# A change to a kernel

A Trainium2 kernel in Tile. Each change is traced through the code before it is run; then its result is given, and at the end why.

## The kernel

This version passes the check below.

~~~python
import math
from contextlib import ExitStack
import concourse.bass as bass
import concourse.tile as tile
from concourse import mybir
from concourse.masks import make_identity
from concourse._compat import with_exitstack
F32 = mybir.dt.float32
AF = mybir.ActivationFunctionType
ALU = mybir.AluOpType
AX = mybir.AxisListType
PSUM = bass.MemoryType.PSUM
P = 128
EPS = 1e-5
@with_exitstack
def tile_perceiver_layer(
    ctx: ExitStack,
    tc: tile.TileContext,
    x: bass.AP,
    context: bass.AP,
    wqT: bass.AP,
    bq: bass.AP,
    wk: bass.AP,
    bk: bass.AP,
    wvT: bass.AP,
    bv: bass.AP,
    woT: bass.AP,
    bo: bass.AP,
    wlT: bass.AP,
    wrT: bass.AP,
    att_l: bass.AP,
    att_r: bass.AP,
    wfT: bass.AP,
    ln_gamma: bass.AP,
    ln_beta: bass.AP,
    router_wT: bass.AP,
    router_b: bass.AP,
    w1: bass.AP,
    b1: bass.AP,
    w2: bass.AP,
    b2: bass.AP,
    out: bass.AP,
):
    nc = tc.nc
    B, T, D = x.shape
    S = context.shape[1]
    NT = B * T
    NTT = NT // P
    ND = D // P
    H = 8
    HD = D // H
    E = b2.shape[0]
    NP1 = w1.shape[1]
    NP2 = w2.shape[1]
    SB = 512
    NSB = -(-S // SB)
    SCALE = 1.0 / math.sqrt(D / 16)
    xf = x.flatten_outer_dims()
    outf = out.flatten_outer_dims()
    const = ctx.enter_context(tc.tile_pool(name="const", bufs=1))
    small = ctx.enter_context(tc.tile_pool(name="small", bufs=2))
    ident = const.tile([P, P], F32, name="ident")
    make_identity(nc, ident)
    eps = const.tile([P, 1], F32, name="eps")
    nc.vector.memset(eps, EPS)
    xs = [const.tile([P, D], F32, name=f"xs{t}") for t in range(NTT)]
    def load_x(t):
        nc.sync.dma_start(out=xs[t], in_=xf[t * P : (t + 1) * P, :])
    def load_cols(src, name):
        t = const.tile([P, src.shape[1]], F32, name=name)
        nc.gpsimd.dma_start(out=t, in_=src)
        return t
    def load_rows(src, name, pool=const):
        t = pool.tile([P, src.shape[0]], F32, name=name)
        nc.gpsimd.dma_start(out=t, in_=src.partition_broadcast(P))
        return t
    bq_sb = load_cols(bq, "bq_sb")
    bk_sb = load_cols(bk, "bk_sb")
    bv_sb = load_cols(bv, "bv_sb")
    b1_sb = load_cols(b1, "b1_sb")
    attl_sb = load_rows(att_l, "attl_sb")
    attr_sb = load_rows(att_r, "attr_sb")
    rb_sb = load_rows(router_b, "rb_sb")
    b2_sb = const.tile([E, D], F32, name="b2_sb")
    nc.gpsimd.dma_start(out=b2_sb, in_=b2)
    rw_sb = const.tile([P, ND, E], F32, name="rw_sb")
    nc.gpsimd.dma_start(out=rw_sb, in_=router_wT)
    same = const.tile([P, P], F32, name="same")
    nc.gpsimd.memset(same, 0.0)
    for i in range(P // T):
        nc.gpsimd.memset(same[i * T : (i + 1) * T, i * T : (i + 1) * T], 1.0)
    stacked = const.tile([P, T], F32, name="stacked")
    nc.vector.tensor_tensor(stacked, ident[:, 0:T], ident[:, T : 2 * T], ALU.add)
    before = const.tile([P, E, E], F32, name="before")
    nc.gpsimd.memset(before, 0.0)
    for e in range(1, E):
        nc.gpsimd.memset(before[:, e, 0:e], 1.0)
    b1_rows = const.tile([P, b1.shape[1] // P, P], F32, name="b1_rows")
    tri = const.tile([P, P], F32, name="tri")
    nc.gpsimd.memset(tri, 1.0)
    nc.gpsimd.affine_select(
        out=tri, in_=tri, pattern=[[1, P]], compare_op=ALU.is_gt, fill=0.0, base=0,
        channel_multiplier=-1,
    )
    ones = const.tile([P, P], F32, name="ones")
    nc.gpsimd.memset(ones, 1.0)
    first = const.tile([P, E], F32, name="first")
    for e in range(E):
        nc.gpsimd.memset(first[:, e : e + 1], float(e * NT))
    masks = const.tile([P, NTT, E], F32, name="masks")
    place = const.tile([P, NTT, 2], mybir.dt.int32, name="place")
    weight = const.tile([P, NTT, 2], F32, name="weight")
    counts = const.tile([1, E], mybir.dt.int32, name="counts")
    scatters = []
    dram = ctx.enter_context(tc.tile_pool(name="dram", bufs=1, space=bass.MemoryType.DRAM))
    sorted_x = dram.tile([E * NT, D], F32, name="sorted_x")
    sorted_y = dram.tile([E * NT, D], F32, name="sorted_y")
    NPAN = NP1 + NP2
    PAN = w1.shape[4]
    EARLY, LATE = 9, 8
    panels = {}
    def load_panel(n):
        e, i = divmod(n, NPAN)
        t = (early[0] if n % (EARLY + LATE) < EARLY else late).tile([P, PAN], F32, tag="panel", name="panel")
        src = w1[e, i, :, 0, :] if i < NP1 else w2[e, i - NP1].rearrange("p c d -> p (c d)")
        nc.sync.dma_start(out=t, in_=src)
        panels[n] = t
    def layernorm(dst, src):
        mean, rstd = moments(src)
        nc.vector.tensor_scalar(dst, src, mean, rstd, ALU.subtract, ALU.mult)
    def moments(src):
        stats = small.tile([P, 6], F32, tag="stats", name="stats")
        mv = small.tile([P, 2], F32, tag="mv", name="mv")
        rstd = small.tile([P, 1], F32, tag="rstd", name="rstd")
        nc.vector.bn_stats(out=stats, in_=src)
        nc.vector.bn_aggr(out=mv, in_=stats)
        nc.scalar.activation(rstd, mv[:, 1:2], AF.Sqrt, bias=eps)
        nc.vector.reciprocal(rstd, rstd)
        return mv[:, 0:1], rstd
    with ExitStack() as attn:
        wide_const = attn.enter_context(tc.tile_pool(name="wide_const", bufs=1))
        wpool = attn.enter_context(tc.tile_pool(name="wpool", bufs=5))
        tok = attn.enter_context(tc.tile_pool(name="tok", bufs=2))
        wide = attn.enter_context(tc.tile_pool(name="wide", bufs=1))
        ps = attn.enter_context(tc.tile_pool(name="ps", bufs=1, space=PSUM))
        cross = ExitStack()
        cpool = cross.enter_context(tc.tile_pool(name="cpool", bufs=8, side="right"))
        tpool = cross.enter_context(tc.tile_pool(name="tpool", bufs=2, side="right"))
        issued = []
        def in_line(ins):
            if issued:
                tc.add_manual_dep(
                    ins.ins,
                    issued[-1].ins.name,
                    mybir.DependencyInfo(
                        mybir.DependencyClass.NoSync, mybir.DependencyReason.DATA
                    ),
                    reason="TensorE's program",
                )
            issued.append(ins)
        clock = [0.0]
        def transpose(out, in_, identity):
            in_line(nc.tensor.transpose(out, in_, identity))
            clock[0] += 0.13
        def matmul(out, lhsT, rhs, **flags):
            in_line(nc.tensor.matmul(out, lhsT, rhs, **flags))
            columns = math.prod(out.shape[1:])
            clock[0] += max(0.12, columns * (1.8e-3 if out.shape[0] > T else 1.0e-3))
        def load_weight(src):
            t = wpool.tile([P, ND, D], F32, tag="w", name="w")
            nc.sync.dma_start(out=t, in_=src.rearrange("(k p) e -> p k e", p=P))
            return t
        def bank(t, shape, use, name):
            if t < NTT - 1 or not cross_done:
                tag, bufs = {"turn": ("tr", 1), "few": ("s", 1)}.get(use, ("mm", 2))
            else:
                tag, bufs = {"turn": ("ctr", 2), "few": ("csc", 1), "left": ("ctr", 2)}.get(use, ("av", 1))
            return ps.tile(shape, F32, tag=tag, name=name, bufs=bufs)
        def buffers(t):
            return wide if t < NTT - 1 or not cross_done else beside[0]
        def pair(t):
            return 2 if buffers(t) is wide else 1
        cross_done, beside = [], []
        def turned(t, src):
            tr = bank(t, [P, ND, P], "turn", "tr")
            for k in range(ND):
                transpose(tr[:, k, :], src[:, k * P : (k + 1) * P], ident)
            dst = buffers(t).tile([P, ND, P], F32, tag="hT", name="hT", bufs=pair(t))
            nc.vector.tensor_copy(dst, tr)
            return dst
        def project_T(t, w, src):
            mm = bank(t, [P, ND, P], "", "mm")
            for m in range(ND):
                for k in range(ND):
                    matmul(
                        mm[:, m, :],
                        w[:, k, m * P : (m + 1) * P],
                        src[:, k, :],
                        start=(k == 0),
                        stop=(k == ND - 1),
                    )
            return mm
        def project(t, w, src, use=""):
            mm = bank(t, [P, D], use, "mm")
            for k in range(ND):
                matmul(mm, src[:, k, :], w[:, k, :], start=(k == 0), stop=(k == ND - 1))
            return mm
        def add_bias(dst, mm, bias):
            for m in range(ND):
                nc.scalar.activation(dst[:, m, :], mm[:, m, :], AF.Identity, bias=bias[:, m : m + 1])
        qks, qbs = {}, {}
        def queries(t):
            xn = wide.tile([P, D], F32, tag="xr", name="xn", bufs=2)
            layernorm(xn, xs[t])
            hT = turned(t, xn)
            yield 0.8
            qT = wide.tile([P, ND, P], F32, tag="vT", name="qT")
            add_bias(qT, project_T(t, wq_sb, hT), bq_sb)
            yield 0.8
            qks[t] = tok.tile([P, ND, P], F32, tag="qk", name="qk", bufs=NTT)
            nc.vector.tensor_copy(qks[t], project_T(t, wk_sb, qT))
            qb_ps = bank(t, [P, 1], "few", "qb_ps")
            for k in range(ND):
                matmul(qb_ps, qT[:, k, :], bk_sb[:, k : k + 1], start=(k == 0), stop=(k == ND - 1))
            qbs[t] = small.tile([P, 1], F32, tag="qb", name="qb", bufs=NTT)
            nc.vector.tensor_scalar(qbs[t], qb_ps, SCALE, None, ALU.mult)
        cs, scs, mxs = {}, {}, {}
        def load_context(t, j):
            n = min(SB, S - j * SB)
            for i in range(2):
                src = context[2 * t + i, j * SB : j * SB + n, :]
                if n == SB:
                    c = cpool.tile([P, SB // P, D], F32, tag="c", name="c")
                    nc.sync.dma_start(out=c, in_=src.rearrange("(c p) d -> p c d", p=P))
                else:
                    assert n <= P
                    c = cpool.tile([P, 1, D], F32, tag="cl", name="cl", bufs=2)
                    nc.sync.dma_start(out=c[:n, 0, :], in_=src)
                cs[t, j, i] = c
        def scores(t, lag):
            waiting = []
            for j in range(NSB):
                n = min(SB, S - j * SB)
                if j == 0:
                    scs[t] = tpool.tile([P, S], F32, tag="sc", name="sc")
                    mxs[t] = small.tile([P, NSB], F32, tag="mx", name="mx")
                held_ps = []
                def product(j, n, held_ps, k, cT):
                    if not held_ps:
                        held_ps.append(ps.tile([P, SB], F32, tag="csc", name="sc_ps"))
                    sc_ps = held_ps[0]
                    for i in range(2):
                        matmul(
                            sc_ps[i * T : (i + 1) * T, :n],
                            qks[t][:, k, i * T : (i + 1) * T],
                            cT[i],
                            start=(k == 0),
                            stop=(k == ND - 1),
                        )
                    if k == ND - 1:
                        blk = scs[t][:, j * SB : j * SB + n]
                        nc.scalar.activation(blk, sc_ps[:, :n], AF.Identity, bias=qbs[t], scale=SCALE)
                        nc.vector.tensor_reduce(mxs[t][:, j : j + 1], blk, AX.X, ALU.max)
                def copy(i, dst, tr):
                    if i:
                        nc.scalar.copy(dst, tr)
                    else:
                        nc.vector.tensor_copy(dst, tr)
                for k in range(ND if n == SB else 1):
                    if n == SB:
                        cT = tpool.tile([P, 2, SB], F32, tag="cT", name="cT", bufs=4)
                    else:
                        cT = tpool.tile([P, 2, ND, n], F32, tag="cT", name="cT", bufs=4)
                    for i in range(2):
                        if n == SB:
                            tr = ps.tile([P, SB], F32, tag="ctr", name="ctr", bufs=2)
                            for c in range(SB // P):
                                transpose(
                                    tr[:, c * P : (c + 1) * P],
                                    cs[t, j, i][:, c, k * P : (k + 1) * P],
                                    ident,
                                )
                            copy(i, cT[:, i, :], tr)
                        else:
                            tr = ps.tile([P, ND, n], F32, tag="ctr", name="ctr", bufs=2)
                            for k in range(ND):
                                transpose(
                                    tr[:, k, :],
                                    cs[t, j, i][:n, 0, k * P : (k + 1) * P],
                                    ident[:n, :n],
                                )
                            copy(i, cT[:, i], tr)
                        yield 0.0
                    if n == SB:
                        waiting.append(
                            lambda j=j, n=n, h=held_ps, k=k, cT=cT: product(
                                j, n, h, k, [cT[:, 0, :], cT[:, 1, :]]
                            )
                        )
                    else:
                        def products(j=j, n=n, h=held_ps, cT=cT):
                            for k in range(ND):
                                product(j, n, h, k, [cT[:, 0, k, :], cT[:, 1, k, :]])
                        waiting.append(products)
                    if len(waiting) > lag:
                        waiting.pop(0)()
                        yield 0.0
            while waiting:
                waiting.pop(0)()
                yield 0.0
        def average(t):
            nmax = small.tile([P, 1], F32, tag="nmax", name="nmax")
            nc.vector.tensor_reduce(nmax, mxs[t], AX.X, ALU.max, negate=True)
            ssum = small.tile([P, 1], F32, tag="ssum", name="ssum")
            nc.scalar.activation(scs[t], scs[t], AF.Exp, bias=nmax, accum_out=ssum)
            rsum = small.tile([P, 1], F32, tag="rsum", name="rsum")
            nc.vector.reciprocal(rsum, ssum)
            yield 5.0
            av = ps.tile([P, D], F32, tag="av", name="av")
            pTs = {}
            for j in range(NSB + 1):
                if j < NSB:
                    n = min(SB, S - j * SB)
                    w = min(P, n)
                    nch = -(-n // P)
                    tr = ps.tile([P, SB // P, P], F32, tag="ctr", name="ptr", bufs=2)
                    for c in range(nch):
                        s0 = j * SB + c * P
                        transpose(tr[:w, c, :], scs[t][:, s0 : s0 + w], ident)
                    pT = tpool.tile([P, SB // P, P], F32, tag="pT", name="pT")
                    nc.vector.tensor_copy(pT[:w, :nch, :], tr[:w, :nch, :])
                    pTs[j] = pT, w, nch
                    yield 1.0 if j == 0 else 0.0
                if j > 0:
                    pT, w, nch = pTs[j - 1]
                    for c in range(nch):
                        for i in range(2):
                            matmul(
                                av[i * T : (i + 1) * T, :],
                                pT[:w, c, i * T : (i + 1) * T],
                                cs[t, j - 1, i][:w, c, :],
                                start=(j == 1 and c == 0),
                                stop=(j == NSB and c == nch - 1),
                            )
                        yield 0.0
            avgs[t] = tok.tile([P, D], F32, tag="avg", name="avg")
            nc.vector.tensor_scalar(avgs[t], av, rsum, None, ALU.mult)
        avgs = {}
        def clear(rows_of, avg):
            zeros = wide.tile([P, D], F32, tag="y", name="zeros")
            nc.vector.tensor_tensor(zeros, avg, avg, ALU.is_lt)
            for e in range(E):
                nc.gpsimd.dma_start(
                    out=rows_of[e * NT : (e + 1) * NT, :].rearrange("(j p) d -> p j d", p=P),
                    in_=zeros.unsqueeze(1).to_broadcast([P, NTT, D]),
                )
        def mix(t):
            yield 1.0
            hT = turned(t, avgs[t])
            yield 1.0
            vT = buffers(t).tile([P, ND, P], F32, tag="vT", name="vT")
            add_bias(vT, project_T(t, wv_sb, hT), bv_sb)
            nc.gpsimd.tensor_tensor(xs[t], xs[t], bo_sb, ALU.add)
            yield 1.0
            nc.vector.tensor_tensor(xs[t], project(t, wo_sb, vT), xs[t], ALU.add)
        def clear_probs(pool):
            pr = pool.tile([P, H, P], F32, name="probs", tag="probs")
            nc.gpsimd.memset(pr, 0.0)
            return pr
        def half_score(pool, dst, f, att):
            lk = pool.tile([P, H, HD], F32, tag="lk", name="lk", bufs=2)
            nc.vector.scalar_tensor_tensor(lk, f, 0.01, f, ALU.mult, ALU.max)
            nc.vector.tensor_tensor(lk, lk, att.unsqueeze(1).to_broadcast([P, H, HD]), ALU.mult)
            nc.vector.tensor_reduce(dst, lk, AX.X, ALU.add)
        def per_head(a):
            return a.unsqueeze(2).to_broadcast([a.shape[0], H, T])
        def attend(t):
            wide = buffers(t)
            pr = probs[t == NTT - 1]
            hs = wide.tile([P, D], F32, tag="hs", name="hs")
            layernorm(hs, xs[t])
            yield 4.5
            hT = turned(t, hs)
            yield 1.0
            fr = wide.tile([P, H, HD], F32, tag="fr", name="fr")
            fl = wide.tile([P, H, HD], F32, tag="fl", name="fl")
            nc.scalar.copy(fr.rearrange("p h d -> p (h d)"), project(t, wr_sb, hT))
            nc.scalar.copy(fl.rearrange("p h d -> p (h d)"), project(t, weights[0], hT, "left"))
            sl = small.tile([P, H], F32, tag="sl", name="sl")
            sr = small.tile([P, H], F32, tag="sr", name="sr")
            half_score(wide, sr, fr, attr_sb)
            dg = wide.tile([P, H, T], F32, tag="lk", name="dg", bufs=2)
            nc.vector.tensor_tensor(
                dg, stacked.unsqueeze(1).to_broadcast([P, H, T]), per_head(sr), ALU.mult
            )
            srb = bank(t, [P, H, T], "few", "srb")
            matmul(srb, same, dg, start=True, stop=True)
            half_score(wide, sl, fl, attl_sb)
            score = wide.tile([P, H, T], F32, tag="fl", name="score")
            nc.vector.tensor_tensor(score, srb, per_head(sl), ALU.add)
            mx = small.tile([P, H], F32, tag="mxh", name="mxh")
            nc.vector.tensor_reduce(mx, score, AX.X, ALU.max)
            nc.vector.tensor_tensor(score, score, per_head(mx), ALU.subtract)
            nc.scalar.activation(score, score, AF.Exp)
            ssum = small.tile([P, H], F32, tag="sumh", name="sumh")
            nc.vector.tensor_reduce(ssum, score, AX.X, ALU.add)
            nc.vector.reciprocal(ssum, ssum)
            for i in range(P // T):
                r = slice(i * T, (i + 1) * T)
                nc.vector.tensor_tensor(
                    pr[r, :, i * T : (i + 1) * T], score[r], per_head(ssum[r, :]), ALU.mult
                )
            yield 10.0
            prT = wide.tile([P, H, P], F32, tag="prT", name="prT")
            for g in range(2):
                tr = bank(t, [P, H // 2, P], "left", "pr_ps")
                for c in range(H // 2):
                    transpose(tr[:, c, :], pr[:, g * (H // 2) + c, :], ident)
                nc.scalar.copy(prT[:, g * (H // 2) : (g + 1) * (H // 2), :], tr)
            yield 0.7
            sa_ps = bank(t, [P, ND, P], "", "sa_ps")
            for h in range(H):
                r = (h % 2) * HD
                matmul(sa_ps[r : r + HD, h // 2, :], fr[:, h, :], prT[:, h, :], start=True, stop=True)
            saT = wide.tile([P, ND, P], F32, tag="vT", name="saT")
            nc.scalar.copy(saT, sa_ps)
            yield 1.0
            nc.gpsimd.tensor_tensor(xs[t], xs[t], beta_sb, ALU.add)
            y = wide.tile([P, D], F32, tag="y", name="y")
            nc.vector.tensor_tensor(y, project(t, weights[1], saT), hs, ALU.add)
            mean, rstd = moments(y)
            nc.vector.scalar_tensor_tensor(y, y, mean, gamma_sb, ALU.subtract, ALU.mult)
            nc.vector.scalar_tensor_tensor(xs[t], y, rstd, xs[t], ALU.mult, ALU.add)
        masked = []
        def route(t):
            xn = buffers(t).tile([P, D], F32, tag="xr", name="xr", bufs=pair(t))
            layernorm(xn, xs[t])
            yield 7.5
            rT = turned(t, xn)
            yield 1.0
            lg_ps = bank(t, [P, E], "few", "lg_ps")
            for k in range(ND):
                matmul(lg_ps, rT[:, k, :], rw_sb[:, k, :], start=(k == 0), stop=(k == ND - 1))
            lg = small.tile([P, E], F32, tag="lg", name="lg")
            nc.vector.tensor_tensor(lg, lg_ps, rb_sb, ALU.add)
            full = [P, E, E]
            above = small.tile(full, F32, tag="above", name="above", bufs=1)
            equal = small.tile(full, F32, tag="equal", name="equal", bufs=1)
            other = lg.unsqueeze(1).to_broadcast(full)
            mine = lg.unsqueeze(2).to_broadcast(full)
            nc.vector.tensor_tensor(above, other, mine, ALU.is_gt)
            nc.vector.tensor_tensor(equal, other, mine, ALU.is_equal)
            nc.vector.tensor_tensor(equal, equal, before, ALU.mult)
            nc.vector.tensor_tensor(above, above, equal, ALU.add)
            rank = small.tile([P, E], F32, tag="rank", name="rank")
            nc.vector.tensor_reduce(rank, above, AX.X, ALU.add)
            nc.vector.tensor_scalar(masks[:, t, :], rank, 1.5, None, ALU.is_lt)
            masked.append(t)
            yield 2.0
            while len(masked) < t:
                yield 0.5
            pos = bank(t, [P, E], "few", "pos")
            for u in range(t + 1):
                matmul(
                    pos, tri if u == t else ones, masks[:, u, :], start=(u == 0), stop=(u == t)
                )
            picks = small.tile([P, 2, E], F32, tag="picks", name="picks")
            nc.vector.tensor_scalar(picks[:, 0, :], rank, 0.5, None, ALU.is_lt)
            nc.vector.tensor_scalar(picks[:, 1, :], rank, 1.0, None, ALU.is_equal)
            top = small.tile([P, 1], F32, tag="top", name="top")
            nc.vector.tensor_reduce(top, lg, AX.X, ALU.max, negate=True)
            told = small.tile([P, 2, E], F32, tag="told", name="told")
            nc.scalar.activation(told[:, 1, :], lg, AF.Exp, bias=top)
            nc.vector.tensor_tensor(told[:, 1, :], told[:, 1, :], masks[:, t, :], ALU.mult)
            norm = small.tile([P, 1], F32, tag="norm", name="norm")
            nc.vector.tensor_reduce(norm, told[:, 1, :], AX.X, ALU.add)
            nc.vector.reciprocal(norm, norm)
            nc.vector.tensor_scalar(told[:, 1, :], told[:, 1, :], norm, None, ALU.mult)
            nc.vector.tensor_tensor(told[:, 0, :], pos, first, ALU.add)
            both = small.tile([P, 2, 2, E], F32, tag="both", name="both", bufs=2)
            nc.vector.tensor_tensor(
                both,
                picks.unsqueeze(2).to_broadcast([P, 2, 2, E]),
                told.unsqueeze(1).to_broadcast([P, 2, 2, E]),
                ALU.mult,
            )
            found = small.tile([P, 2, 2], F32, tag="found", name="found")
            nc.vector.tensor_reduce(found, both, AX.X, ALU.add)
            nc.vector.tensor_copy(place[:, t, :], found[:, :, 0])
            nc.vector.tensor_copy(weight[:, t, :], found[:, :, 1])
            for c in range(2):
                scatter = nc.gpsimd.indirect_dma_start(
                    out=sorted_x,
                    out_offset=bass.IndirectOffsetOnAxis(ap=place[:, t, c : c + 1], axis=0),
                    in_=xn,
                    in_offset=None,
                )
                for other in scatters:
                    tc.declare_no_dep(scatter.ins, other.ins, reason="no two tokens share a row")
                scatters.append(scatter)
            yield 2.0
            tg = bank(t, [E, P], "turn", "tg")
            transpose(tg, told[:, 1, :], ident)
            gT = small.tile([E, P], F32, tag="gT", name="gT", bufs=2)
            nc.scalar.copy(gT, tg)
            yield 0.8
            mm = bank(t, [P, D], "", "mm")
            matmul(mm, gT, b2_sb, start=True, stop=True)
            nc.vector.tensor_tensor(xs[t], mm, xs[t], ALU.add)
        def hidden_bias_rows():
            for i in range(b1.shape[1] // P):
                tr = bank(0, [P, P], "turn", "tr")
                transpose(tr, b1_sb[:, i * P : (i + 1) * P], ident)
                nc.vector.tensor_copy(b1_rows[:, i, :], tr)
                yield 0.5
        bo_sb = load_rows(bo, "bo_sb", wide_const)
        gamma_sb = load_rows(ln_gamma, "gamma_sb", wide_const)
        beta_sb = load_rows(ln_beta, "beta_sb", wide_const)
        def run(*stages):
            stages = [[s, 0.0] for s in stages]
            while stages:
                at = next((s for s in stages if s[1] <= clock[0]), None)
                if at is None:
                    at = min(stages, key=lambda s: s[1])
                    clock[0] = max(clock[0], at[1])
                wait = next(at[0], None)
                if wait is None:
                    stages.remove(at)
                else:
                    at[1] = clock[0] + wait
        def some(steps, us):
            until = clock[0] + us
            while clock[0] < until:
                next(steps)
        def one_after(*stages):
            for stage in stages:
                yield from stage
        averaged, through = [], []
        def crossing(first):
            for t in range(NTT):
                yield from first if t == 0 else scores(t, 1)
                yield from average(t)
                averaged.append(t)
                if t < 2:
                    clear([sorted_x, sorted_y][t], avgs[t])
                for j in range(1, NSB):
                    if t + 1 < NTT:
                        load_context(t + 1, j)
                if t + 2 < NTT:
                    load_context(t + 2, 0)
            cross.close()
            early.append(ctx.enter_context(tc.tile_pool(name="early", bufs=EARLY, side="right")))
            beside.append(attn.enter_context(tc.tile_pool(name="beside", bufs=1, side="right")))
            cross_done.append(True)
            for n in range(EARLY):
                load_panel(n)
            probs.append(clear_probs(beside[0]))
        def rest_of(tiles):
            for t in tiles:
                while t not in averaged or (len(through) < t if t < NTT - 1 else not cross_done):
                    yield 0.5
                yield from one_after(mix(t), attend(t), route(t))
                through.append(t)
        early = []
        probs = [clear_probs(wide_const)]
        load_x(0)
        load_context(0, 0)
        wq_sb = load_weight(wqT)
        load_x(1)
        wk_sb = load_weight(wk)
        load_context(0, 1)
        load_x(2)
        load_x(3)
        for j in range(2, NSB):
            load_context(0, j)
        wv_sb = load_weight(wvT)
        wo_sb = load_weight(woT)
        wr_sb = load_weight(wrT)
        load_context(1, 0)
        opening = scores(0, 3)
        some(opening, 4.0)
        run(queries(0))
        cross_steps = crossing(opening)
        def others():
            yield from one_after(queries(1), queries(2), queries(3), hidden_bias_rows())
            weights.append(load_weight(wlT))
            weights.append(load_weight(wfT))
            yield from rest_of([0, 1])
        weights = []
        run(others(), cross_steps, rest_of([2]), rest_of([3]))
        cnt = ps.tile([1, E], F32, tag="s", name="cnt")
        for t in range(NTT):
            matmul(cnt, ones[:, 0:1], masks[:, t, :], start=(t == 0), stop=(t == NTT - 1))
        nc.vector.tensor_copy(counts, cnt)
    with ExitStack() as ffn:
        late = ffn.enter_context(tc.tile_pool(name="late", bufs=LATE))
        rows = ffn.enter_context(tc.tile_pool(name="rows", bufs=6))
        cols = ffn.enter_context(tc.tile_pool(name="cols", bufs=2))
        gpool = ffn.enter_context(tc.tile_pool(name="gpool", bufs=2))
        banks = ffn.enter_context(tc.tile_pool(name="banks", bufs=1, space=PSUM))
        PC = PAN // (2 * ND * P)
        PW = PC * P
        NC1 = NP1 * PC
        NC2 = NC1 // NP2
        NB = NT // P
        engines = [mybir.EngineType.PE, mybir.EngineType.Activation, mybir.EngineType.DVE, mybir.EngineType.Pool]
        def load_rows_of(e, j):
            r = rows.tile([P, D], F32, tag="r", name="r")
            at = e * NT + j * P
            read = nc.gpsimd.dma_start(out=r, in_=sorted_x[at : at + P, :])
            for scatter in scatters:
                tc.add_manual_dep(
                    read.ins,
                    scatter.ins.name,
                    mybir.DependencyInfo(
                        mybir.DependencyClass.Sync, mybir.DependencyReason.DATA
                    ),
                    reason="rows of any tile",
                )
            return r
        def turn(r, tag, after=None):
            tr = banks.tile([P, ND, P], F32, tag="t" + tag[0] + tag[-1], name="t")
            for k in range(ND):
                turning = nc.tensor.transpose(tr[:, k, :], r[:, k * P : (k + 1) * P], ident)
                if after is not None:
                    tc.add_manual_dep(
                        turning.ins,
                        after.ins.name,
                        mybir.DependencyInfo(
                            mybir.DependencyClass.NoSync, mybir.DependencyReason.DATA
                        ),
                        reason="TensorE's program",
                    )
            xT = cols.tile([P, ND, P], F32, tag=tag, name=tag, bufs={"xT": NB - 1, "x0": 2}.get(tag, 1))
            nc.vector.tensor_copy(xT, tr)
            return xT
        def w2_chunk(e, c):
            w = panels[e * NPAN + NP1 + c // NC2].rearrange("p (c d) -> p c d", c=NC2)
            return w[:, c % NC2, :]
        def dense(e, j, xT):
            r = load_rows_of(e, j + 1) if j + 1 < NB else None
            g = gpool.tile([P, NC1, P], F32, tag="g", name="g", bufs=1)
            for n in range(NC1):
                w = panels[e * NPAN + n // PC].rearrange(
                    "p (k h c) -> p k h c", k=ND, h=2
                )
                h = banks.tile([P, 2, P], F32, tag="h", name="h", bufs=2)
                for half in range(2):
                    for k in range(ND):
                        last = nc.tensor.matmul(
                            h[:, half, :],
                            w[:, k, half, (n % PC) * P : (n % PC + 1) * P],
                            xT[:, k, :],
                            start=(k == 0),
                            stop=(k == ND - 1),
                        )
                col = e * 2 * NC1 + n
                nc.scalar.activation(
                    g[:, n, :], h[:, 0, :], AF.Silu, bias=b1_sb[:, col : col + 1]
                )
                nc.vector.scalar_tensor_tensor(
                    g[:, n, :],
                    h[:, 1, :],
                    b1_sb[:, col + NC1 : col + NC1 + 1],
                    g[:, n, :],
                    ALU.add,
                    ALU.mult,
                )
            ahead = turn(r, "xT", last) if j + 1 < NB else None
            o = banks.tile([P, D], F32, tag="o", name="o")
            for n in range(NC1):
                nc.tensor.matmul(
                    o, g[:, n, :], w2_chunk(e, n), start=(n == 0), stop=(n == NC1 - 1)
                )
            y = gpool.tile([P, D], F32, tag="y", name="y")
            nc.scalar.copy(y, o)
            nc.gpsimd.dma_start(out=sorted_y[e * NT + j * P : e * NT + (j + 1) * P, :], in_=y)
            return ahead
        def narrow(e, j, xT):
            s = P // 2
            G = P // s
            M = NP1 // G
            W = D // G
            gT = gpool.tile([P, M, PC, P], F32, tag="gT", name="gT", bufs=1)
            for m in range(M):
                h = banks.tile([P, 2, PC, P], F32, tag="hn", name="hn", bufs=2)
                for k in range(ND):
                    for q in range(G):
                        w = panels[e * NPAN + m * G + q].rearrange("p (k c) -> p k c", k=ND)
                        nc.tensor.matmul(
                            h[q * s : (q + 1) * s].rearrange("p h c d -> p (h c d)"),
                            xT[:, k, :s],
                            w[:, k, :],
                            start=(k == 0),
                            stop=(k == ND - 1),
                        )
                    if k == 0:
                        for half in range(2):
                            for c in range(PC):
                                for q in range(G):
                                    at = e * 2 * NC1 + half * NC1 + (m * G + q) * PC + c
                                    nc.tensor.matmul(
                                        h[q * s : (q + 1) * s, half, c, :],
                                        ident[:, at % P : at % P + 1].to_broadcast([P, s]),
                                        b1_rows[:, at // P, :],
                                        start=False,
                                        stop=False,
                                    )
                gn = gpool.tile([P, PC, P], F32, tag="gn", name="gn")
                nc.scalar.activation(gn, h[:, 0], AF.Silu)
                nc.vector.tensor_tensor(gn, h[:, 1], gn, ALU.mult)
                tr = banks.tile([P, PC, P], F32, tag="tn", name="tn")
                for c in range(PC):
                    nc.tensor.transpose(tr[:, c, :], gn[:, c, :], ident)
                nc.vector.tensor_copy(gT[:, m], tr)
            o = banks.tile([P, W], F32, tag="o", name="on")
            for n in range(NC1):
                p, c = divmod(n, PC)
                m, i = divmod(p, G)
                for q in range(G):
                    nc.tensor.matmul(
                        o[q * s : (q + 1) * s, :],
                        gT[:, m, c, i * s : (i + 1) * s],
                        w2_chunk(e, n)[:, q * W : (q + 1) * W],
                        start=(n == 0),
                        stop=(n == NC1 - 1),
                    )
            y = gpool.tile([P, W], F32, tag="yn", name="yn")
            nc.scalar.copy(y, o)
            at = e * NT + j * P
            for q in range(G):
                nc.gpsimd.dma_start(
                    out=sorted_y[at : at + s, q * W : (q + 1) * W], in_=y[q * s : (q + 1) * s, :]
                )
        def arm(cond, label):
            return tc.If(cond, label=label, preferred_fallthrough_block=True)
        def foretell(cond, label):
            tc.mark_branch_hint_location(label, hint=cond, engines=[mybir.EngineType.PE])
        def level(e, j, xT):
            n = held[e]
            with arm(n <= j * P + P // 2, f"narrow_{e}_{j}"):
                foretell(n > j * P + P // 2, f"dense_{e}_{j}")
                narrow(e, j, xT or turn(firsts[0], "xn0"))
            if j == 0:
                tc.no_sync_barrier()
            with arm(n > j * P + P // 2, f"dense_{e}_{j}"):
                if j + 1 < NB:
                    foretell(n > (j + 1) * P, f"more_{e}_{j}")
                ahead = dense(e, j, xT or turn(firsts[0], "xd0"))
                if j + 1 < NB:
                    with arm(n > (j + 1) * P, f"more_{e}_{j}"):
                        level(e, j + 1, ahead)
            if j == 0:
                tc.no_sync_barrier()
        def ask(n):
            while len(panels) < min(E * NPAN, n):
                load_panel(len(panels))
        held = [
            nc.values_load(counts[0:1, e : e + 1], engines=engines, min_val=0, max_val=NT)
            for e in range(E)
        ]
        ask(EARLY + LATE)
        firsts = [load_rows_of(e, 0) for e in range(3)]
        tc.no_sync_barrier()
        level(0, 0, None)
        turned_rows = [None]
        for e in range(1, E):
            ask(e * NPAN + EARLY + LATE)
            if e + 2 < E:
                firsts.append(load_rows_of(e + 2, 0))
            while len(turned_rows) < min(e + 2, E):
                turned_rows.append(turn(firsts[len(turned_rows)], "x0"))
            tc.no_sync_barrier()
            level(e, 0, turned_rows[e])
        for t in range(NTT):
            for c in range(2):
                y = rows.tile([P, D], F32, tag="r", name="back")
                nc.gpsimd.indirect_dma_start(
                    out=y,
                    out_offset=None,
                    in_=sorted_y,
                    in_offset=bass.IndirectOffsetOnAxis(ap=place[:, t, c : c + 1], axis=0),
                )
                nc.vector.scalar_tensor_tensor(
                    xs[t], y, weight[:, t, c : c + 1], xs[t], ALU.mult, ALU.add
                )
            nc.sync.dma_start(out=outf[t * P : (t + 1) * P, :], in_=xs[t])
def _layout(v):
    import numpy as np
    a = {k: np.asarray(x) for k, x in v.items()}
    def cols(b):
        return b.reshape(-1, P).T
    w1, w2 = a["L0_ffn_w1"], a["L0_ffn_w2"]
    E, H2, D = w1.shape
    hid = H2 // 2
    w1p = w1.reshape(E, 2, hid // 256, 256, D // P, P).transpose(0, 2, 5, 4, 1, 3)
    w1p = w1p.reshape(E, hid // 256, P, 1, -1)
    w2p = w2.reshape(E, D, hid // 512, 4, P).transpose(0, 2, 4, 3, 1)
    rw = a["L0_ffn_router_w"].T.reshape(D // P, P, E).transpose(1, 0, 2)
    laid = {
        "x": a["x"],
        "context": a["ctx_1024"],
        "wqT": a["L0_xattn_Wq"].T,
        "bq": cols(a["L0_xattn_bq"]),
        "wk": a["L0_xattn_Wk"],
        "bk": cols(a["L0_xattn_bk"]),
        "wvT": a["L0_xattn_Wv"].T,
        "bv": cols(a["L0_xattn_bv"]),
        "woT": a["L0_xattn_Wo"].T,
        "bo": a["L0_xattn_bo"],
        "wlT": a["L0_attn_Wl"].T,
        "wrT": a["L0_attn_Wr"].T,
        "att_l": a["L0_attn_att_l"].reshape(-1),
        "att_r": a["L0_attn_att_r"].reshape(-1),
        "wfT": a["L0_attn_Wf"].T,
        "ln_gamma": a["L0_attn_ln_gamma"],
        "ln_beta": a["L0_attn_ln_beta"],
        "router_wT": rw,
        "router_b": a["L0_ffn_router_b"],
        "w1": w1p,
        "b1": cols(a["L0_ffn_b1"]),
        "w2": w2p,
        "b2": a["L0_ffn_b2"],
    }
    return {k: np.ascontiguousarray(x) for k, x in laid.items()}
def kernel(**inputs):
    import concourse.bacc as _bacc
    import concourse.tile as _tile
    from concourse import mybir as _mybir
    from concourse.bass_utils import run_bass_kernel_spmd as _run
    nc = _bacc.Bacc("TRN2", target_bir_lowering=False, num_devices=1)
    arrays, args = {}, []
    for name, a in _layout(inputs).items():
        arrays[f"in_{name}_dram"] = a
        args.append(
            nc.dram_tensor(
                f"in_{name}_dram", a.shape, _mybir.dt.from_np(a.dtype), kind="ExternalInput"
            ).ap()
        )
    shape = inputs["x"].shape
    args.append(nc.dram_tensor("out_0_dram", shape, F32, kind="ExternalOutput").ap())
    with _tile.TileContext(nc) as tc:
        tile_perceiver_layer(tc, *args)
    r = _run(nc, [arrays], core_ids=[0])
    return r.results[0]["out_0_dram"]
~~~

## The check

Each version is built for the chip and then run in the instruction-level simulator with its race detector on. The run must end, and the outputs must be finite and agree with the reference within bounds. A version can fail by a data race, a semaphore race, a deadlock, NaN or inf, wrong values, a read of memory that it has not written, or a refusal by the build. The simulator fills memory that was never written with NaN and refuses most reads of bytes that still belong to an earlier tile. Tile gives a tile its slot at its first write; tiles of one tag take their slots in the order in which the code first writes them, while other ready work may be reordered; a deadlock over slots is found when the kernel is built.

## Change 1, to the kernel above

~~~diff
--- before.py
+++ after.py
@@ -109,12 +109,18 @@
         nc.gpsimd.memset(first[:, e : e + 1], float(e * NT))
     masks = const.tile([P, NTT, E], F32, name="masks")
     place = const.tile([P, NTT, 2], mybir.dt.int32, name="place")
-    weight = const.tile([P, NTT, 2], F32, name="weight")
     counts = const.tile([1, E], mybir.dt.int32, name="counts")
     scatters = []
+    number = const.tile([P, 1], F32, name="number")
+    nc.gpsimd.iota(
+        number, pattern=[[0, 1]], base=1, channel_multiplier=1, allow_small_or_imprecise_dtypes=True
+    )
+    beyond = const.tile([P, 1], F32, name="beyond")
+    nc.gpsimd.tensor_scalar(beyond, number, float(NT), None, ALU.add)
     dram = ctx.enter_context(tc.tile_pool(name="dram", bufs=1, space=bass.MemoryType.DRAM))
-    sorted_x = dram.tile([E * NT, D], F32, name="sorted_x")
-    sorted_y = dram.tile([E * NT, D], F32, name="sorted_y")
+    WIDE = D + 1 + E
+    sorted_x = dram.tile([E * NT, WIDE], F32, name="sorted_x")
+    total = [dram.tile([1 + NT + P, D // 2], F32, name=f"total{h}") for h in range(2)]
     NPAN = NP1 + NP2
     PAN = w1.shape[4]
     EARLY, LATE = 9, 8
@@ -210,7 +216,7 @@
                 nc.scalar.activation(dst[:, m, :], mm[:, m, :], AF.Identity, bias=bias[:, m : m + 1])
         qks, qbs = {}, {}
         def queries(t):
-            xn = wide.tile([P, D], F32, tag="xr", name="xn", bufs=2)
+            xn = wide.tile([P, WIDE], F32, tag="xr", name="xn", bufs=2)[:, :D]
             layernorm(xn, xs[t])
             hT = turned(t, xn)
             yield 0.8
@@ -346,14 +352,17 @@
             avgs[t] = tok.tile([P, D], F32, tag="avg", name="avg")
             nc.vector.tensor_scalar(avgs[t], av, rsum, None, ALU.mult)
         avgs = {}
-        def clear(rows_of, avg):
-            zeros = wide.tile([P, D], F32, tag="y", name="zeros")
-            nc.vector.tensor_tensor(zeros, avg, avg, ALU.is_lt)
+        def clear(avg):
+            zeros = wide.tile([P, WIDE], F32, tag="xr", name="zeros", bufs=2)
+            nc.vector.tensor_tensor(zeros[:, :D], avg, avg, ALU.is_lt)
+            nc.vector.tensor_copy(zeros[:, D:], zeros[:, : 1 + E])
             for e in range(E):
                 nc.gpsimd.dma_start(
-                    out=rows_of[e * NT : (e + 1) * NT, :].rearrange("(j p) d -> p j d", p=P),
-                    in_=zeros.unsqueeze(1).to_broadcast([P, NTT, D]),
-                )
+                    out=sorted_x[e * NT : (e + 1) * NT, :].rearrange("(j p) d -> p j d", p=P),
+                    in_=zeros.unsqueeze(1).to_broadcast([P, NTT, WIDE]),
+                )
+            for h in range(2):
+                nc.gpsimd.dma_start(out=total[h][1 + NT :, :], in_=zeros[:, : D // 2])
         def mix(t):
             yield 1.0
             hT = turned(t, avgs[t])
@@ -433,8 +442,10 @@
             nc.vector.scalar_tensor_tensor(xs[t], y, rstd, xs[t], ALU.mult, ALU.add)
         masked = []
         def route(t):
-            xn = buffers(t).tile([P, D], F32, tag="xr", name="xr", bufs=pair(t))
+            row = buffers(t).tile([P, WIDE], F32, tag="xr", name="xr", bufs=pair(t))
+            xn = row[:, :D]
             layernorm(xn, xs[t])
+            nc.gpsimd.tensor_scalar(row[:, D : D + 1], number, float(t * P), None, ALU.add)
             yield 7.5
             rT = turned(t, xn)
             yield 1.0
@@ -477,22 +488,18 @@
             nc.vector.reciprocal(norm, norm)
             nc.vector.tensor_scalar(told[:, 1, :], told[:, 1, :], norm, None, ALU.mult)
             nc.vector.tensor_tensor(told[:, 0, :], pos, first, ALU.add)
-            both = small.tile([P, 2, 2, E], F32, tag="both", name="both", bufs=2)
             nc.vector.tensor_tensor(
-                both,
-                picks.unsqueeze(2).to_broadcast([P, 2, 2, E]),
-                told.unsqueeze(1).to_broadcast([P, 2, 2, E]),
-                ALU.mult,
+                picks, picks, told[:, 0, :].unsqueeze(1).to_broadcast([P, 2, E]), ALU.mult
             )
-            found = small.tile([P, 2, 2], F32, tag="found", name="found")
-            nc.vector.tensor_reduce(found, both, AX.X, ALU.add)
-            nc.vector.tensor_copy(place[:, t, :], found[:, :, 0])
-            nc.vector.tensor_copy(weight[:, t, :], found[:, :, 1])
+            found = small.tile([P, 2], F32, tag="found", name="found")
+            nc.vector.tensor_reduce(found, picks, AX.X, ALU.add)
+            nc.vector.tensor_copy(place[:, t, :], found)
+            nc.vector.tensor_copy(row[:, D + 1 :], told[:, 1, :])
             for c in range(2):
                 scatter = nc.gpsimd.indirect_dma_start(
                     out=sorted_x,
                     out_offset=bass.IndirectOffsetOnAxis(ap=place[:, t, c : c + 1], axis=0),
-                    in_=xn,
+                    in_=row,
                     in_offset=None,
                 )
                 for other in scatters:
@@ -507,6 +514,11 @@
             mm = bank(t, [P, D], "", "mm")
             matmul(mm, gT, b2_sb, start=True, stop=True)
             nc.vector.tensor_tensor(xs[t], mm, xs[t], ALU.add)
+            for h in range(2):
+                nc.gpsimd.dma_start(
+                    out=total[h][1 + t * P : 1 + (t + 1) * P, :],
+                    in_=xs[t][:, h * D // 2 : (h + 1) * D // 2],
+                )
         def hidden_bias_rows():
             for i in range(b1.shape[1] // P):
                 tr = bank(0, [P, P], "turn", "tr")
@@ -541,8 +553,8 @@
                 yield from first if t == 0 else scores(t, 1)
                 yield from average(t)
                 averaged.append(t)
-                if t < 2:
-                    clear([sorted_x, sorted_y][t], avgs[t])
+                if t == 0:
+                    clear(avgs[t])
                 for j in range(1, NSB):
                     if t + 1 < NTT:
                         load_context(t + 1, j)
@@ -604,10 +616,8 @@
         NC2 = NC1 // NP2
         NB = NT // P
         engines = [mybir.EngineType.PE, mybir.EngineType.Activation, mybir.EngineType.DVE, mybir.EngineType.Pool]
-        def load_rows_of(e, j):
-            r = rows.tile([P, D], F32, tag="r", name="r")
-            at = e * NT + j * P
-            read = nc.gpsimd.dma_start(out=r, in_=sorted_x[at : at + P, :])
+        def read_sorted(out, at, n, first, end):
+            read = nc.gpsimd.dma_start(out=out, in_=sorted_x[at : at + n, first:end])
             for scatter in scatters:
                 tc.add_manual_dep(
                     read.ins,
@@ -617,7 +627,28 @@
                     ),
                     reason="rows of any tile",
                 )
+        def load_rows_of(e, j):
+            r = rows.tile([P, D], F32, tag="r", name="r")
+            read_sorted(r, e * NT + j * P, P, 0, D)
             return r
+        def load_shares(e, j, s):
+            shares = rows.tile([P, 1 + E], F32, tag="shares", name="shares", bufs=2)
+            for q in range(P // s):
+                read_sorted(shares[q * s : (q + 1) * s, :], e * NT + j * P, s, D, WIDE)
+            to = rows.tile([P, 1], mybir.dt.int32, tag="to", name="to", bufs=2)
+            row = rows.tile([P, 1], F32, tag="row", name="row", bufs=2)
+            nc.vector.tensor_scalar(row, shares[:, 0:1], 0.0, beyond, ALU.is_equal, ALU.mult)
+            nc.vector.tensor_tensor(row, row, shares[:, 0:1], ALU.add)
+            nc.vector.tensor_copy(to, row)
+            return to, shares[:, 1 + e : 2 + e]
+        def add_to_total(h, y, to):
+            nc.gpsimd.indirect_dma_start(
+                out=total[h],
+                out_offset=bass.IndirectOffsetOnAxis(ap=to, axis=0),
+                in_=y,
+                in_offset=None,
+                compute_op=ALU.add,
+            )
         def turn(r, tag, after=None):
             tr = banks.tile([P, ND, P], F32, tag="t" + tag[0] + tag[-1], name="t")
             for k in range(ND):
@@ -639,6 +670,7 @@
             return w[:, c % NC2, :]
         def dense(e, j, xT):
             r = load_rows_of(e, j + 1) if j + 1 < NB else None
+            to, weight = load_shares(e, j, P)
             g = gpool.tile([P, NC1, P], F32, tag="g", name="g", bufs=1)
             for n in range(NC1):
                 w = panels[e * NPAN + n // PC].rearrange(
@@ -673,14 +705,16 @@
                     o, g[:, n, :], w2_chunk(e, n), start=(n == 0), stop=(n == NC1 - 1)
                 )
             y = gpool.tile([P, D], F32, tag="y", name="y")
-            nc.scalar.copy(y, o)
-            nc.gpsimd.dma_start(out=sorted_y[e * NT + j * P : e * NT + (j + 1) * P, :], in_=y)
+            nc.vector.tensor_scalar(y, o, weight, None, ALU.mult)
+            for h in range(2):
+                add_to_total(h, y[:, h * D // 2 : (h + 1) * D // 2], to)
             return ahead
         def narrow(e, j, xT):
             s = P // 2
             G = P // s
             M = NP1 // G
             W = D // G
+            to, weight = load_shares(e, j, s)
             gT = gpool.tile([P, M, PC, P], F32, tag="gT", name="gT", bufs=1)
             for m in range(M):
                 h = banks.tile([P, 2, PC, P], F32, tag="hn", name="hn", bufs=2)
@@ -726,12 +760,9 @@
                         stop=(n == NC1 - 1),
                     )
             y = gpool.tile([P, W], F32, tag="yn", name="yn")
-            nc.scalar.copy(y, o)
-            at = e * NT + j * P
+            nc.vector.tensor_scalar(y, o, weight, None, ALU.mult)
             for q in range(G):
-                nc.gpsimd.dma_start(
-                    out=sorted_y[at : at + s, q * W : (q + 1) * W], in_=y[q * s : (q + 1) * s, :]
-                )
+                add_to_total(q, y[q * s : (q + 1) * s, :], to[:s])
         def arm(cond, label):
             return tc.If(cond, label=label, preferred_fallthrough_block=True)
         def foretell(cond, label):
@@ -772,19 +803,8 @@
                 turned_rows.append(turn(firsts[len(turned_rows)], "x0"))
             tc.no_sync_barrier()
             level(e, 0, turned_rows[e])
-        for t in range(NTT):
-            for c in range(2):
-                y = rows.tile([P, D], F32, tag="r", name="back")
-                nc.gpsimd.indirect_dma_start(
-                    out=y,
-                    out_offset=None,
-                    in_=sorted_y,
-                    in_offset=bass.IndirectOffsetOnAxis(ap=place[:, t, c : c + 1], axis=0),
-                )
-                nc.vector.scalar_tensor_tensor(
-                    xs[t], y, weight[:, t, c : c + 1], xs[t], ALU.mult, ALU.add
-                )
-            nc.sync.dma_start(out=outf[t * P : (t + 1) * P, :], in_=xs[t])
+        for h in range(2):
+            nc.sync.dma_start(out=outf[:, h * D // 2 : (h + 1) * D // 2], in_=total[h][1 : 1 + NT, :])
 def _layout(v):
     import numpy as np
     a = {k: np.asarray(x) for k, x in v.items()}
~~~

### Trace

1. The hunks, in order.
- Const: `weight` goes. `number` [P,1] (iota) and `beyond` [P,1] come. `sorted_x` widens to WIDE = D+1+E, `sorted_y` goes, and `total[0..1]` become DRAM tiles [1+NT+P, D//2].
- `queries`: `xn` is a slice of a WIDE tile, tag "xr".
- `clear`: zeros move from tag "y" to "xr"; they fill `sorted_x` and rows 1+NT onward of both totals.
- `route`: `row` is WIDE and carries the token number and E gates; `both` goes; `xs[t]` is stored to the totals.
- `crossing`: one `clear`, at t == 0.
- FFN helpers: `read_sorted`, `load_shares` (tags shares, to, row, 2 bufs each), `add_to_total` (accumulating indirect DMA).
- `dense` and `narrow`: the output is multiplied by its gate and added to the totals.
- End: the gathers go; two DRAM-to-DRAM copies write the output.

2. Shapes. `stacked` needs 2T = 128, so T = 64. `sa_ps[r : r + HD, h // 2, :]` fits HD = 64, so D = 512 and ND = 4. `probs[t == NTT - 1]` and `load_x(3)` give NTT = 4, NT = 512. E is not printed; each total has 641 rows of 256 columns.

3. Do token numbers map inside the totals? `iota(base=1, channel_multiplier=1)` gives 1..128. Route writes `number + t * P`: t=0 gives 1..128, t=1 gives 129..256, t=3 gives 385..512. Stores go to rows `1 + t*P : 1 + (t+1)*P`, the same rows. An empty sorted row has number 0, so `is_equal` times `beyond` gives 513+p, and adding 0 leaves 513..640. The last index is 640 in 641 rows. Bounds close, and every value is exact in fp32 before the int32 copy.

4. Are indices unique within one accumulating DMA? The Trainium skill's DMA page says a repeated destination loses addends. Real tokens appear once per expert, since the two picks have ranks 0 and 1 in distinct experts. Empty rows get 513+p, distinct per partition. In narrow, `to[:s]` covers p = 0..63 and gives 513..576. The indices are unique.

5. Is every accumulated-into element written first? Rows 1..512 are stored by four routes, after the final `nc.vector.tensor_tensor(xs[t], mm, xs[t], ALU.add)`. Rows 513..640 are zeroed by `total[h][1 + NT :, :]`, 128 rows. Row 0 is never written. No index is 0, because a zero number is replaced, and the final copy reads `[1 : 1 + NT]`. Row 0 would matter only if the accumulate were taken to read its whole `out` view; the addressed rows alone are data. The old code cleared all of `sorted_y` although its gathers named only written rows, so a whole-view check cannot be excluded from the printed lines. This stays a residual risk.

6. Can two accumulates overlap? The same page says a concurrent accumulate to the same bytes loses a write. Expert 0 and expert 1 may share a token, both on `total[h]`. No `declare_no_dep` covers the adds; that call is only for the `sorted_x` scatters. Both name the tile `total[h]`, so a tracked write-after-write dependency orders them with a completion wait. In one narrow, q=0 and q=1 use different tiles. The stores in route and the zero fill are tracked on the same tiles, and the final `nc.sync.dma_start` reads them, so it waits too.

7. Do reads of `sorted_x` still wait for all eight scatters? `read_sorted` keeps the loop adding a Sync edge from each scatter to each read, and both `load_rows_of` and `load_shares` go through it. The clear precedes every scatter through the tracked dependency on `sorted_x`. Ordered.

8. Is all of `row` written before its scatter? Columns 0..511 come from layernorm, 512 from gpsimd `tensor_scalar`, and 513 onward from `tensor_copy(row[:, D + 1 :], told[:, 1, :])`, E wide on both sides. The scatter comes after. `clear` writes `zeros[:, :D]`, then 1+E more columns from already written zeros. `avg < avg` is 0.

9. Is the gate right? A token's row lands in both experts' segments with all E normalized masked gates. The reader takes `shares[:, 1 + e : 2 + e]`, where column 0 is the number, so that is expert e. Empty rows have gate 0 and finite y (their input is zeros), so the addend is 0. `picks * told[:,0,:]` summed gives the two places, as before. The bias b2 is still added through `gT`. In narrow, rows 0..63 hold columns 0..255 and rows 64..127 hold columns 256..511; both halves of `shares` load the same 64 sorted rows, so the per-partition gate matches y. `add_to_total(q, y[q*s...], to[:s])` sends half q to total q. In dense, h=1 takes y[:,256:512]. Both agree with the output columns.

10. Does "xr" with two slots deadlock? `queries` uses xn last in `turned`, before its first yield, so its slot frees from already traced instructions. `clear` runs directly after `averaged.append(0)` with no yield, and route(0) waits for that, so no route holds a slot then. Zeros' readers, E+2 DMAs, are traced at once. Routes 0, 1, 2 run in turn through `through`; route(3) waits for `cross_done` and uses `beside`. No cycle arises.

11. FFN slots. shares, to and row have two buffers each; their last reader (multiply for shares, add for to, `tensor_copy(to, row)` for row) is traced before the next level's load, since nested `level(e, j + 1, ahead)` follows `dense`. The Pool queue issues shares loads, then adds that wait for y; y depends on nothing Pool issues later. Pool is among `engines`, so it branches with the arms.

12. Operands. `tensor_scalar(y, o, weight, ...)` on VectorE reads one PSUM tensor and a pointer scalar in SBUF: legal. Mixed immediate and [P,1] scalars are fp32. GpSimd's new ops touch SBUF only. Accumulate during DMA is issued from GpSimd, as the DMA page requires, with no cast. The narrow q=1 add has data on partitions 64..127 and offsets on 0..63; the offsets are data read separately, and the Trainium skill does not state a matching rule.

13. Space. "xr" grows by 4·(1+E) bytes per buffer, `both` and `weight` are gone, and the FFN additions are tiny. Growth is small. The final copy is DRAM to DRAM with 1 KiB rows.

14. Weighing. Indices, coverage, gates and ordering close. The riskiest access is the accumulate into `total[h]`, closed by unique `to` values and by the zero fill `total[h][1 + NT :, :]` with the stores in route; the unwritten row 0 is left as a small doubt, which would show as G or E. The forecast is that the version passes.

Verdict before the run: it passes the check (chance of passing: 73 in 100).

### Result

The version passed the check. It also gave the right result on a Trainium2 chip.

## Why change 1 passed

A near version was refused by the build:

~~~text
AssertionError: indirect_dma_start: the indexed AP [[512, 513], [1, 256]] (in_ when in_offset is given, out when out_offset is given) must be contiguous. The chip reads each indexed row at base + index * (product of the sizes after the offset axis) and ignores the AP's strides. Index a contiguous view instead, for example flatten the tensor and multiply the indices by the real row stride.
  line 785, in tile_perceiver_layer: level(0, 0, None)
  line 763, in level: narrow(e, j, xT or turn(firsts[0], "xn0"))
  line 754, in narrow: add_to_total(y[q * s : (q + 1) * s, :], to[:s], slice(q * W, (q + 1) * W))
  line 635, in add_to_total: nc.gpsimd.indirect_dma_start(
~~~

From that version to this one (the hunks that bear on the fault; 4 others are left out):

~~~diff
--- before.py
+++ after.py
@@ -116,8 +116,10 @@
         number, pattern=[[0, 1]], base=1, channel_multiplier=1, allow_small_or_imprecise_dtypes=True
     )
+    beyond = const.tile([P, 1], F32, name="beyond")
+    nc.gpsimd.tensor_scalar(beyond, number, float(NT), None, ALU.add)
     dram = ctx.enter_context(tc.tile_pool(name="dram", bufs=1, space=bass.MemoryType.DRAM))
     WIDE = D + 1 + E
     sorted_x = dram.tile([E * NT, WIDE], F32, name="sorted_x")
-    total = dram.tile([1 + NT, D], F32, name="total")
+    total = [dram.tile([1 + NT + P, D // 2], F32, name=f"total{h}") for h in range(2)]
     NPAN = NP1 + NP2
     PAN = w1.shape[4]
@@ -630,9 +637,12 @@
                 read_sorted(shares[q * s : (q + 1) * s, :], e * NT + j * P, s, D, WIDE)
             to = rows.tile([P, 1], mybir.dt.int32, tag="to", name="to", bufs=2)
-            nc.vector.tensor_copy(to, shares[:, 0:1])
+            row = rows.tile([P, 1], F32, tag="row", name="row", bufs=2)
+            nc.vector.tensor_scalar(row, shares[:, 0:1], 0.0, beyond, ALU.is_equal, ALU.mult)
+            nc.vector.tensor_tensor(row, row, shares[:, 0:1], ALU.add)
+            nc.vector.tensor_copy(to, row)
             return to, shares[:, 1 + e : 2 + e]
-        def add_to_total(y, to, c):
+        def add_to_total(h, y, to):
             nc.gpsimd.indirect_dma_start(
-                out=total[:, c],
+                out=total[h],
                 out_offset=bass.IndirectOffsetOnAxis(ap=to, axis=0),
                 in_=y,
@@ -752,5 +763,5 @@
             nc.vector.tensor_scalar(y, o, weight, None, ALU.mult)
             for q in range(G):
-                add_to_total(y[q * s : (q + 1) * s, :], to[:s], slice(q * W, (q + 1) * W))
+                add_to_total(q, y[q * s : (q + 1) * s, :], to[:s])
         def arm(cond, label):
             return tc.If(cond, label=label, preferred_fallthrough_block=True)
~~~

The riskiest place is the accumulating scatter in `narrow`, which needs only half of each row: 256 of D = 512 columns.

The near version passed `out=total[:, c]` with `slice(q * W, (q + 1) * W)`. The build printed that view as `[[512, 513], [1, 256]]`: 513 rows, 512 elements apart, 256 elements used. The message states the rule: the chip forms a row address as base + index × (product of the sizes after the offset axis) and ignores the strides. Index i would therefore step 256·i elements where 512·i was meant. The traceback reaches it through `narrow`. The call that `dense` made in that version is not printed.

This version makes two tiles, `total = [dram.tile([1 + NT + P, D // 2], F32, name=f"total{h}") for h in range(2)]`, and passes `out=total[h]`. Row stride and row size are both 256, so the rule holds for `add_to_total(q, y[q * s : (q + 1) * s, :], to[:s])` and for both calls in `dense`.

The same hunks send empty rows to 513+p through `beyond`, where the near version sent them all to row 0. The DMA page of the Trainium skill wants unique indices in an accumulating scatter. The near version does not test that: the build stopped first.

The trace in hindsight. Steps 3, 4 and 9 carry the values: real tokens go to 1..512, empty rows to 513..640 of 641, and an empty row's gate is 0. Steps 6 and 7 rest on Tile's tracking of `total[h]` and on the kept Sync edges.

The decisive legality question was not asked. Step 12 checks engine, dtype and partitions, but not whether the view indexed by `to` is contiguous; step 14 credits unique indices and the zero fill. The outcome is right, with that reason missing.

The result settles one open doubt: the unwritten row 0 of step 5 is harmless for this kernel in the simulator and in the chip run. The q = 1 add of step 12, with data on partitions 64..127 and offsets on 0..63, was accepted by the build; the result bears out its values only if some expert's count led into `narrow`, and the counts are not printed.

To carry over. When a change points an indirect DMA at part of a row, compare the indexed view's row stride with the product of its sizes after the offset axis; they must be equal, as they are for one tile per column half and not for a column slice of a wider tile.
